# A change to a kernel

A Trainium2 kernel in Tile. Each change is traced through the code before it is run; then its result is given, and at the end why.

## The inputs

The reference program's inputs, by name, type and shape:

~~~text
x: float32 [1, 4096, 512]
ctx_1024: float32 [1, 3202, 512]
itok_BxS2_4_31999: int32 [1, 3202]
ctxb_2048x64: float32 [1, 3202, 64]
L0_xattn_A: float32 [64, 64]
L0_xattn_Bmat: float32 [512, 64]
L0_xattn_Cmat: float32 [64, 512]
L0_xattn_W_in: float32 [512, 512]
L0_xattn_b_in: float32 [512]
L0_xattn_W_qkv: float32 [1536, 512]
L0_xattn_b_qkv: float32 [1536]
L0_xattn_W_o: float32 [512, 512]
L0_xattn_b_o: float32 [512]
L0_xattn_W_prog: float32 [512, 64]
L0_xattn_b_prog: float32 [512]
L0_xattn_g1: float32 [512]
L0_xattn_beta1: float32 [512]
L0_xattn_g2: float32 [512]
L0_xattn_beta2: float32 [512]
~~~

## The kernel

This version passes the check below.

~~~python
from contextlib import ExitStack
import concourse.bass as bass
import concourse.tile as tile
from concourse import mybir
from concourse.masks import make_identity
from concourse._compat import with_exitstack
F32 = mybir.dt.float32
BF16 = mybir.dt.bfloat16
I32 = mybir.dt.int32
AF = mybir.ActivationFunctionType
ALU = mybir.AluOpType
AX = mybir.AxisListType
PSUM = bass.MemoryType.PSUM
DRAM = bass.MemoryType.DRAM
T, S2, H, NH, HD, NS = 4096, 3202, 512, 8, 64, 64
P = 128
NC = H // P
NCH = 26
CK = 124
NDC = NCH // 2
GC = 4
QB = 512
NQB = T // QB
NT = QB // P
QU = QB // 2
LAG = 3
EPS = 1e-5
L = 16
LT = 8
PRE = 2 * LT
NCK = T // L // 2
TOL = 2.0**-21
def keys(c):
    return CK if c < GC else CK - 1
def key0(c):
    return c * (CK - 1) + min(c, GC)
@with_exitstack
def xattn_ssm_kernel(
    ctx: ExitStack,
    tc: tile.TileContext,
    x: bass.AP,
    ctx_in: bass.AP,
    ctxb: bass.AP,
    at: bass.AP,
    bmat: bass.AP,
    cmat: bass.AP,
    w_in: bass.AP,
    b_in: bass.AP,
    wqkv_t: bass.AP,
    b_qkv: bass.AP,
    wo_t: bass.AP,
    b_o: bass.AP,
    wprog_t: bass.AP,
    b_prog: bass.AP,
    g1: bass.AP,
    beta1: bass.AP,
    g2: bass.AP,
    beta2: bass.AP,
    out: bass.AP,
):
    nc = tc.nc
    dram = ctx.enter_context(tc.tile_pool(name="dram", bufs=1, space=DRAM))
    x1d = dram.tile([T, H], F32, name="x1d")
    kd = dram.tile([NC, NDC, P, 2 * CK], F32, name="kd")
    vd = dram.tile([NC, NDC, CK, 2, P], F32, name="vd")
    const = ctx.enter_context(tc.tile_pool(name="const", bufs=1))
    u = const.tile([P, L, NCK], F32, name="u")
    END = NCK - QU // L
    nc.gpsimd.memset(u[NS:, :, END:], 0.0)
    ident = const.tile([P, P], F32, name="ident")
    make_identity(nc, ident)
    zeros = const.tile([P, H], BF16, name="zeros")
    nc.gpsimd.memset(zeros, 0.0)
    ones = const.tile([P, HD], F32, name="ones")
    nc.vector.memset(ones, 1.0)
    neg_half = const.tile([P, 1], F32, name="neg_half")
    nc.gpsimd.memset(neg_half, -0.5)
    g1s = const.tile([P, NC], F32, name="g1s")
    be1s = const.tile([P, NC], F32, name="be1s")
    g2s = const.tile([P, NC], F32, name="g2s")
    be2s = const.tile([P, NC], F32, name="be2s")
    bqkv = const.tile([P, 3 * NC], F32, name="bqkv")
    wc = const.tile([P, NC, NS], F32, name="wc")
    bu = const.tile([P, 1], F32, name="bu")
    rowb = const.tile([P, H], F32, name="rowb")
    modb = const.tile([P, H], F32, name="modb")
    a_t = const.tile([P, P], F32, name="a_t")
    nc.vector.memset(a_t, 0.0)
    actx = ctx.enter_context(ExitStack())
    kv = actx.enter_context(tc.tile_pool(name="kv", bufs=1))
    wq = kv.tile([P, NC, H], F32, name="wq")
    wo = kv.tile([P, NC, H], F32, name="wo")
    ln = actx.enter_context(tc.tile_pool(name="ln", bufs=2))
    def normalize(xt, n, name, later=False, pool=None):
        pool = pool or ln
        st = pool.tile([P, nc.vector.BN_STATS_DIM], F32, tag="st", name=f"st_{name}")
        nc.vector.bn_stats(st[:n], xt[:n])
        mv = pool.tile([P, nc.vector.BN_AGGR_DIM], F32, tag="mv", name=f"mv_{name}")
        nc.vector.bn_aggr(mv[:n], st[:n])
        ve = pool.tile([P, 1], F32, tag="ve", name=f"ve_{name}")
        nc.gpsimd.tensor_scalar(ve[:n], mv[:n, 1:2], EPS, None, ALU.add)
        rstd = pool.tile([P, 1], F32, tag="rstd", name=f"rstd_{name}")
        nc.gpsimd.tensor_tensor(rstd[:n], ve[:n], neg_half[:n], ALU.pow)
        nmr = pool.tile([P, 1], F32, tag="nmr", name=f"nmr_{name}")
        nc.gpsimd.tensor_scalar(
            nmr[:n], mv[:n, 0:1], rstd[:n], -1.0, ALU.mult, ALU.mult
        )
        def scaled():
            xh = pool.tile([P, H], F32, tag="xh", name=f"xh_{name}")
            nc.scalar.activation(
                xh[:n], xt[:n], AF.Identity, bias=nmr[:n], scale=rstd[:n]
            )
            return xh
        return scaled if later else scaled()
    def transposes(pool, tag, xh, n, name):
        tp = pool.tile([P, NC, P], F32, tag=tag, name=f"tp_{name}")
        for c in range(NC):
            nc.tensor.transpose(
                tp[:, c, :n], xh[:n, c * P : (c + 1) * P], ident[:n, :n]
            )
        return tp[:, :, :n]
    xp_ = actx.enter_context(tc.tile_pool(name="xp", bufs=2))
    xnp = actx.enter_context(tc.tile_pool(name="xnp", bufs=2))
    qp = actx.enter_context(tc.tile_pool(name="qp", bufs=6))
    ps_m = actx.enter_context(tc.tile_pool(name="ps_m", bufs=2, space=PSUM))
    qt = {}
    def queries(Q, fetched=None):
        xns = []
        for half in range(2):
            xn = xnp.tile([P, NC, QU], F32, tag="xn", name=f"xn_{Q}_{half}")
            xns.append(xn)
            for t in range(NT // 2):
                r = Q * QB + half * QU + t * P
                if fetched:
                    xt = fetched[:, half * (NT // 2) + t, :]
                else:
                    xt = xp_.tile([P, H], F32, tag="x", name=f"x_{r}", bufs=3)
                    nc.sync.dma_start(xt, x[r : r + P, :])
                    yield False
                scaled = normalize(xt, P, f"x{r}", later=True)
                yield False
                yield False
                xh = scaled()
                yield False
                tp = transposes(ps_m, "m", xh, P, f"x{r}")
                yield True
                nc.scalar.copy(xn[:, :, t * P : (t + 1) * P], tp)
                yield False
                yield False
        for hp in range(NC):
            pq = ps_m.tile([P, 512], F32, tag="m", name=f"pq_{Q}_{hp}")
            for half in range(2):
                for i in range(NC):
                    nc.tensor.matmul(
                        pq[:, half * QU : (half + 1) * QU],
                        wq[:, i, hp * P : (hp + 1) * P],
                        xns[half][:, i, :],
                        start=(i == 0),
                        stop=(i == NC - 1),
                    )
            yield True
            t = qp.tile([P, QB], F32, tag="q", name=f"q_{Q}_{hp}")
            nc.scalar.activation(
                t, pq, AF.Identity, bias=bias[:, hp : hp + 1], scale=HD**-0.5
            )
            qt[Q, hp] = t
            yield False
    prep = ExitStack()
    kps = prep.enter_context(tc.tile_pool(name="kps", bufs=2, space=PSUM))
    wp = prep.enter_context(tc.tile_pool(name="wkv", bufs=1))
    cin = prep.enter_context(tc.tile_pool(name="cin", bufs=3))
    ctp = prep.enter_context(tc.tile_pool(name="cT", bufs=2))
    wsrc = wqkv_t.rearrange("(c p) o -> p c o", p=P)
    bias = const.tile([P, 3 * NC], F32, name="bias")
    wk = wp.tile([P, NC, H], F32, name="wk")
    wv = wp.tile([P, NC, H], F32, name="wv")
    raw = [wp.tile([P, NC, H], F32, name=f"raw_{k}") for k in "qkv"]
    def fetch_w(k, queue, part=slice(0, NC)):
        queue.dma_start(raw[k][:, part], wsrc[:, part, k * H : (k + 1) * H])
    def gain(k, w):
        for i in range(NC):
            nc.vector.tensor_scalar(
                w[:, i, :], raw[k][:, i, :], g1s[:, i : i + 1], None, ALU.mult
            )
    def shift(k):
        pr = ps_m.tile([P, 512], F32, tag="m", name=f"pr_{k}")
        for i in range(NC):
            nc.tensor.matmul(
                pr[0:1, :], be1s[:, i : i + 1], raw[k][:, i, :],
                start=(i == 0), stop=(i == NC - 1),
            )
        yield
        row = wp.tile([1, H], F32, name=f"shift_{k}")
        nc.vector.tensor_copy(row, pr[0:1, :])
        yield
        pb = ps_m.tile([P, 512], F32, tag="m", name=f"pb_{k}")
        for o in range(NC):
            nc.tensor.matmul(
                pb[:, o : o + 1], row[:, o * P : (o + 1) * P], ones[0:1, 0:1],
                start=True, stop=True,
            )
        yield
        nc.vector.tensor_tensor(
            bias[:, k * NC : (k + 1) * NC],
            pb[:, :NC],
            bqkv[:, k * NC : (k + 1) * NC],
            ALU.add,
        )
        yield
    def side():
        fetch_w(0, nc.scalar)
        yield from shift(2)
        win = wp.tile([P, NC, H], F32, name="win")
        nc.scalar.dma_start(win, w_in.rearrange("(c p) i -> p c i", p=P))
        bm = wp.tile([P, NC, NS], F32, name="bm")
        nc.scalar.dma_start(bm, bmat.rearrange("(c p) s -> p c s", p=P))
        bi = wp.tile([P, NC], F32, name="bi")
        nc.scalar.dma_start(bi, b_in)
        gain(0, wq)
        yield from shift(0)
        cb = wp.tile([P, S2 // P, NS], F32, name="cb")
        a = S2 // P * P
        nc.scalar.dma_start(cb, ctxb[:a, :].rearrange("(p c) d -> p c d", p=P))
        cb2 = wp.tile([S2 - a, NS], F32, name="cb2")
        nc.scalar.dma_start(cb2, ctxb[a:, :])
        x0 = wp.tile([P, NT, H], F32, name="x0")
        yield
        nc.vector.tensor_scalar(bias[:, :NC], bias[:, :NC], HD**-0.5, None, ALU.mult)
        nc.scalar.dma_start(rowb, b_o.rearrange("(a h) -> a h", a=1).to_broadcast([P, H]))
        nc.scalar.dma_start(modb, b_prog.to_broadcast([P, H]))
        wp_t = wp.tile([NS, H], F32, name="wp_t")
        nc.scalar.dma_start(wp_t, wprog_t)
        for k in (0, NS):
            nc.scalar.dma_start(a_t[k : k + NS, k : k + NS], at)
        yield
        nc.scalar.dma_start(wo, wo_t.rearrange("(c p) o -> p c o", p=P))
        pw = ps_m.tile([P, 512], F32, tag="m", name="pw")
        for c in range(NC):
            nc.tensor.matmul(
                pw[:NS, :], bm[:, c, :], win[:, c, :], start=(c == 0), stop=(c == NC - 1)
            )
        yield
        wct = wp.tile([NS, H], F32, name="wct")
        nc.vector.tensor_copy(wct, pw[:NS, :])
        yield
        pt = ps_m.tile([P, NC, P], F32, tag="m", name="pt")
        for i in range(NC):
            nc.tensor.transpose(
                pt[:, i, :NS], wct[:, i * P : (i + 1) * P], ident[:NS, :NS]
            )
        yield
        wcr = wp.tile([P, NC, NS], F32, name="wcr")
        nc.vector.tensor_copy(wcr, pt[:, :, :NS])
        for i in range(NC):
            nc.vector.tensor_scalar(
                wc[:, i, :], wcr[:, i, :], g2s[:, i : i + 1], None, ALU.mult
            )
        yield
        pb = ps_m.tile([P, 512], F32, tag="m", name="pb")
        for c in range(NC):
            nc.tensor.matmul(
                pb[:NS, 0:1], bm[:, c, :], bi[:, c : c + 1], start=(c == 0), stop=False
            )
        for i in range(NC):
            nc.tensor.matmul(
                pb[:NS, 0:1], wcr[:, i, :], be2s[:, i : i + 1], start=False, stop=(i == NC - 1)
            )
        yield
        for k in (0, NS):
            nc.vector.tensor_copy(bu[k : k + NS], pb[:NS, 0:1])
        sums = wp.tile([P, NS], F32, name="sums")
        nc.vector.tensor_reduce(sums, cb.rearrange("p c d -> p d c"), AX.X, ALU.add)
        nc.scalar.dma_start(x0, x[:QB, :].rearrange("(t p) h -> p t h", p=P))
        yield
        pm = ps_m.tile([P, 512], F32, tag="m", name="pm")
        for i, t in enumerate((sums, cb2)):
            n = t.shape[0]
            nc.tensor.matmul(
                pm[:NS, 0:1], t, ones[:n, 0:1], start=(i == 0), stop=(i == 1)
            )
        yield
        nc.vector.tensor_scalar(a_t, a_t, 0.5, None, ALU.mult)
        mean = wp.tile([NS, 1], F32, name="mean")
        nc.vector.tensor_scalar(mean, pm[:NS, 0:1], 1.0 / S2, None, ALU.mult)
        yield
        for dst, terms in (
            (modb, [(mean, wp_t)]),
            (rowb, [(bias[:, 2 * NC + c : 2 * NC + c + 1], wo[:, c, :]) for c in range(NC)]),
        ):
            pr = ps_m.tile([P, 512], F32, tag="m", name="pr")
            for i, (left, right) in enumerate(terms):
                nc.tensor.matmul(
                    pr, left.to_broadcast([left.shape[0], P]), right,
                    start=(i == 0), stop=(i == len(terms) - 1),
                )
            yield
            nc.vector.tensor_tensor(dst, pr, dst, ALU.add)
            yield
        yield from queries(0, x0)
    cxs, xhs, cts = {}, {}, {}
    def load_chunk(c):
        if c < NCH:
            n = keys(c)
            xt = cin.tile([CK, H], F32, tag="cx", name=f"cx_{c}", bufs=8)
            nc.sync.dma_start(xt[:n], ctx_in[key0(c) : key0(c) + n, :])
            cxs[c] = xt
    def norm_chunk(c):
        if c < NCH:
            xhs[c] = normalize(cxs.pop(c), keys(c), f"c{c}", pool=cin)
    def turn_chunk(c):
        if c < NCH:
            g, n = c // GC, keys(c)
            if c % GC == 0:
                cts[g] = ctp.tile([P, NC, GC * CK], F32, tag="ct", name=f"ct_{g}")
            o = key0(c) - key0(g * GC)
            copy = nc.vector.tensor_copy if c % 2 else nc.scalar.copy
            copy(cts[g][:, :, o : o + n], transposes(kps, "t", xhs.pop(c), n, f"c{c}"))
    with tc.manual_schedule():
        load_chunk(0)
        nc.scalar.dma_start(g1s, g1)
        fetch_w(2, nc.scalar, slice(0, NC // 2))
        fetch_w(2, nc.sync, slice(NC // 2, NC))
        load_chunk(1)
        load_chunk(2)
        fetch_w(1, nc.scalar)
        load_chunk(3)
        for t, src in ((be1s, beta1), (bqkv, b_qkv), (g2s, g2), (be2s, beta2)):
            nc.sync.dma_start(t, src)
        for c in range(4, 7):
            load_chunk(c)
        norm_chunk(0)
        turn_chunk(0)
        gain(2, wv)
        norm_chunk(1)
        turn_chunk(1)
        norm_chunk(2)
        work = side()
        first = shift(1)
        for c in range(NCH):
            load_chunk(c + 7)
            norm_chunk(c + 3)
            g, n = c // GC, keys(c)
            ct, o = cts[g], key0(c) - key0(g * GC)
            pv = kps.tile([P, 512], F32, tag="v", name=f"pv_{c}")
            for i in range(NC):
                nc.tensor.matmul(
                    pv[:n, :H],
                    ct[:, i, o : o + n],
                    wv[:, i, :],
                    start=(i == 0),
                    stop=(i == NC - 1),
                )
            turn_chunk(c + 2)
            vs = cin.tile([CK, NC, P], F32, tag="vs", name=f"vs_{c}")
            nc.scalar.copy(vs[:n], pv[:n, :H])
            nc.sync.dma_start(
                vd[:, c // 2, :n, c % 2, :].rearrange("h p d -> p h d"), vs[:n]
            )
            if c < GC:
                if c == 1:
                    gain(1, wk)
                for _ in range((0, 1, 1, 2)[c]):
                    next(first)
            else:
                next(work, None)
            if c % GC < GC - 1 and c < NCH - 1:
                continue
            n_g = o + n
            for hp in range(NC):
                pk = kps.tile([P, 512], F32, tag="k", name=f"pk_{g}_{hp}")
                for i in range(NC):
                    nc.tensor.matmul(
                        pk[:, :n_g],
                        wk[:, i, hp * P : (hp + 1) * P],
                        ct[:, i, :n_g],
                        start=(i == 0),
                        stop=(i == NC - 1),
                    )
                ks = cin.tile([P, GC * CK], F32, tag="ks", name=f"ks_{g}_{hp}")
                nc.scalar.activation(
                    ks[:, :n_g], pk[:, :n_g], AF.Identity, bias=bias[:, NC + hp : NC + hp + 1]
                )
                for b in range(g * GC, c + 1, 2):
                    m, k = 2 * keys(b), key0(b) - key0(g * GC)
                    nc.sync.dma_start(kd[hp, b // 2, :, :m], ks[:, k : k + m])
                for _ in range(2 if g > 1 else 1):
                    next(work, None)
        left = sum(1 for _ in work)
        assert left == 0, left
    prep.close()
    lctx = ctx.enter_context(ExitStack())
    ps_s = lctx.enter_context(tc.tile_pool(name="ps_s", bufs=2, space=PSUM))
    ps_b = lctx.enter_context(tc.tile_pool(name="ps_b", bufs=1, space=PSUM))
    ps_o = lctx.enter_context(tc.tile_pool(name="ps_o", bufs=1, space=PSUM))
    accp = actx.enter_context(tc.tile_pool(name="accp", bufs=2))
    op = actx.enter_context(tc.tile_pool(name="op", bufs=6))
    small = actx.enter_context(tc.tile_pool(name="small", bufs=2))
    kp = lctx.enter_context(tc.tile_pool(name="kp", bufs=NDC))
    sp_ = lctx.enter_context(tc.tile_pool(name="sp_", bufs=NDC + LAG + 4))
    o_t = {}
    def scores(w, c):
        n, q = keys(2 * c), w["q"]
        s = ps_s.tile([P, 2, 2, QU], F32, tag="s", name=f"s_{w['name']}_{c}")
        for b in range(2):
            for a in range(2):
                r = slice(a * HD, (a + 1) * HD)
                nc.tensor.matmul(
                    s[:n, a, b, :],
                    kts[(*w["at"][:2], c)][r, b * n : (b + 1) * n],
                    q[r],
                    start=True,
                    stop=True,
                )
        t = sp_.tile([CK, 2, 2, QU], F32, tag="s", name=f"p_{w['name']}_{c}")
        w["s"][c] = t
        w.setdefault("ps", {})[c] = s
        nc.scalar.copy(t[:n], s[:n])
    def running(w, c):
        n, s = keys(2 * c), w["ps"].pop(c)
        if c == 0:
            w["top"] = w["s"][0]
            return
        before = w["top"]
        if c == 1:
            w["top"] = accp.tile([CK, 2, 2, QU], F32, tag="top", name=f"top_{w['name']}")
        nc.vector.tensor_tensor(w["top"][:n], s[:n], before[:n], ALU.max)
    def maximum(w):
        m = small.tile([P, 2, 2], F32, tag="m", name=f"m_{w['name']}")
        tps = []
        for t in range(2):
            tp = ps_m.tile([P, 2, 2, CK], F32, tag="m", name=f"tt_{w['name']}_{t}")
            tps.append(tp)
            for a in range(2):
                for b in range(2):
                    nc.tensor.transpose(
                        tp[:, a, b, :],
                        w["top"][:, a, b, t * P : (t + 1) * P],
                        ident[:CK, :CK],
                    )
        yield
        for t in range(2):
            nc.vector.tensor_reduce(
                m[:, t, :], tps[t].rearrange("p a b k -> p a (b k)"), AX.X, ALU.max
            )
        yield
        mb = ps_b.tile([P, 2, QU], F32, tag="b", name=f"mb_{w['name']}")
        w["mb"] = mb
        for t in range(2):
            for a in range(2):
                nc.tensor.transpose(
                    mb[:CK, a, t * P : (t + 1) * P],
                    m[:, t, a : a + 1].to_broadcast([P, CK]),
                    ident,
                )
    def subtract(w, c):
        n, t = keys(2 * c), w["s"][c]
        nc.vector.tensor_tensor(
            t[:n],
            t[:n],
            w["mb"][:n].unsqueeze(2).to_broadcast([n, 2, 2, QU]),
            ALU.subtract,
        )
    def weights(w, c):
        n, t = keys(2 * c), w["s"][c]
        nc.scalar.activation(t[:n], t[:n], AF.Exp)
        if w["last"] and c in PE_SUMS:
            return
        before = w.get("acc")
        if before is None:
            w["acc"] = t
            return
        if c == 1:
            w["acc"] = accp.tile([CK, 2, 2, QU], F32, tag="acc", name=f"acc_{w['name']}")
        nc.gpsimd.tensor_tensor(w["acc"][:n], t[:n], before[:n], ALU.add)
    def product(w, c):
        n, t = keys(2 * c), w["s"].pop(c)
        if c == 0:
            w["po"] = ps_o.tile([P, 2, QU], F32, tag="o", name=f"po_{w['name']}")
        for b in range(2):
            for a in range(2):
                nc.tensor.matmul(
                    w["po"][a * HD : (a + 1) * HD, 0, :],
                    vts[(*w["at"][:2], c)][:n, b, a * HD : (a + 1) * HD],
                    t[:n, a, b, :],
                    start=(c == 0 and b == 0),
                    stop=(c == NDC - 1 and b == 1),
                )
        if w["last"] and c in PE_SUMS:
            if c == PE_SUMS[0]:
                w["pd"] = ps_m.tile([P, 512], F32, tag="m", name=f"pd_{w['name']}")
            sums(w["pd"], t, n, c == PE_SUMS[0], False)
    def sums(pd, t, n, start, stop):
        for b in range(2):
            for a in range(2):
                nc.tensor.matmul(
                    pd[a * HD : (a + 1) * HD, :QU],
                    ones[:n],
                    t[:n, a, b, :],
                    start=(start and b == 0),
                    stop=(stop and b == 1),
                )
    def finish_last(w):
        Q, hp, half = w["at"]
        o = op.tile([P, QU], F32, tag="o", name=f"o_{Q}_{hp}_{half}", bufs=12)
        o_t[Q, hp, half] = o
        nc.scalar.copy(o, w["po"][:, 0, :])
        sums(w["pd"], w["acc"], CK, False, True)
        yield
        rd = op.tile([P, QU], F32, tag="rd", name="rd_last", bufs=1)
        for t in range(2):
            nc.vector.reciprocal(
                rd[:, t * P : (t + 1) * P], w["pd"][:, t * P : (t + 1) * P]
            )
            if t == 0:
                yield
        nc.vector.tensor_tensor(o, o, rd, ALU.mult)
        yield
    def finish(w):
        Q, hp, half = w["at"]
        name = w["name"]
        o = op.tile([P, QU], F32, tag="o", name=f"o_{Q}_{hp}_{half}", bufs=12)
        o_t[Q, hp, half] = o
        nc.scalar.copy(o, w["po"][:, 0, :])
        acc = w["acc"]
        both = accp.tile([CK, 2, QU], F32, tag="both", name=f"both_{name}", bufs=1)
        nc.gpsimd.tensor_tensor(both, acc[:, :, 0, :], acc[:, :, 1, :], ALU.add)
        yield False
        yield False
        pd = ps_m.tile([P, 2, 2, CK], F32, tag="m", name=f"pd_{name}")
        for t in range(2):
            for a in range(2):
                nc.tensor.transpose(
                    pd[:, t, a, :], both[:, a, t * P : (t + 1) * P], ident[:CK, :CK]
                )
        yield True
        rd = small.tile([P, 2, 2], F32, tag="rd", name=f"rd_{name}")
        nc.vector.tensor_reduce(rd, pd, AX.X, ALU.add)
        nc.vector.reciprocal(rd, rd)
        wide = op.tile([P, 2, 2, HD], F32, tag="rd", name=f"wide_{name}", bufs=1)
        nc.scalar.copy(wide, rd.unsqueeze(3).to_broadcast([P, 2, 2, HD]))
        yield False
        yield False
        rb = ps_m.tile([P, 512], F32, tag="m", name=f"rb_{name}")
        for t in range(2):
            nc.tensor.transpose(
                rb[:, t * P : (t + 1) * P],
                wide[:, t].rearrange("p a d -> p (a d)"),
                ident,
            )
        yield True
        nc.vector.tensor_tensor(o, o, rb[:, :QU], ALU.mult)
        yield False
    def project(Q, tiles=range(NT), wait=0):
        for _ in range(wait):
            yield False
        for t in tiles:
            r = Q * QB + t * P
            xt = xp_.tile([P, H], F32, tag="x", name=f"xr_{r}", bufs=3)
            nc.sync.dma_start(xt, x[r : r + P, :])
            yield False
            nc.gpsimd.tensor_tensor(xt, xt, rowb, ALU.add)
            pa = ps_m.tile([P, H], F32, tag="m", name=f"pa_{r}")
            for c in range(NC):
                nc.tensor.matmul(
                    pa,
                    o_t[Q, c, t // 2][:, t % 2 * P : (t % 2 + 1) * P],
                    wo[:, c, :],
                    start=(c == 0),
                    stop=(c == NC - 1),
                )
            yield True
            x1 = xp_.tile([P, H], F32, tag="x1", name=f"x1_{r}")
            nc.vector.tensor_tensor(x1, pa, xt, ALU.add)
            scaled = normalize(x1, P, f"y{r}", later=True)
            nc.gpsimd.tensor_tensor(xt, x1, modb, ALU.add)
            yield False
            yield False
            yield False
            xh = scaled()
            yield False
            nc.sync.dma_start(x1d[r : r + P, :], xt)
            tp = transposes(ps_m, "m", xh, P, f"y{r}")
            yield True
            xn = xp_.tile([P, NC, P], F32, tag="xn2", name=f"xn2_{r}", bufs=1)
            nc.scalar.copy(xn, tp)
            yield False
            yield False
            half, c0 = divmod(r // L, NCK)
            hs = slice(half * NS, (half + 1) * NS)
            pu = ps_m.tile([P, P], F32, tag="m", name=f"pu_{r}")
            for c in range(NC):
                nc.tensor.matmul(
                    pu[hs], wc[:, c, :], xn[:, c, :], start=(c == 0), stop=(c == NC - 1)
                )
            yield True
            nc.vector.tensor_scalar(
                u[hs, :, c0 : c0 + P // L].rearrange("s j c -> s c j"),
                pu[hs].rearrange("s (c j) -> s c j", j=L),
                bu[hs],
                2.0,
                ALU.add,
                ALU.mult,
            )
            yield False
    kts, vts = {}, {}
    def load_k(i, c):
        Q, hp, half = units[i]
        if half == 0 or Q == NQB - 1:
            t = kp.tile([P, 2 * CK], F32, tag="k", name=f"k_{Q}_{hp}_{half}_{c}")
            n = 2 * keys(2 * c)
            nc.sync.dma_start(t[:, :n], kd[hp, c, :, :n])
            kts[Q, hp, c] = t
    def load_v(i, c):
        Q, hp, half = units[i]
        if half == 0 or Q == NQB - 1:
            t = kp.tile([CK, 2, P], F32, tag="v", name=f"v_{Q}_{hp}_{half}_{c}")
            n = keys(2 * c)
            nc.sync.dma_start(t[:n], vd[hp, c, :n])
            vts[Q, hp, c] = t
    units = [(Q, hp, half) for Q in range(NQB - 1) for hp in range(NC) for half in range(2)]
    units += [(NQB - 1, hp, half) for half in range(2) for hp in range(NC)]
    steps = [(i, c) for i in range(len(units)) for c in range(NDC)]
    AHEAD, AHEAD_V = 5, 10
    VL = 2
    TO = 0
    PE_SUMS = range(2, NDC, 2)
    ws, first, rest = {}, [], []
    held = {}
    def at(k):
        if 0 <= k < len(steps):
            return ws[steps[k][0]], steps[k][1]
    def background(more=True):
        for k, g in enumerate((first, rest)):
            for again in range(2):
                if not g or not (more or held.get(k)):
                    break
                was = held.get(k)
                held[k] = next(g[0], None)
                if held[k] is None:
                    g.pop(0)
                    continue
                if not was:
                    break
    x1r = x1d.rearrange("(v c j) o -> v j c o", v=2, j=L)
    outr = out.rearrange("(v c j) o -> v j c o", v=2, j=L)
    counts = (NCK, END)
    sv, rows, xl = {}, {}, []
    LAST = T - QU
    def fetch(j):
        if j not in rows:
            rows[j] = sp_.tile([P, 2, H], F32, tag="s", name=f"row_{j}")
        for v, n in enumerate(counts):
            nc.sync.dma_start(rows[j][:n, v, :], x1r[v, j, :n])
    def last_fetch():
        for g in range(2):
            r = LAST + g * P
            t = xp_.tile([P, H], F32, tag="x", name=f"xr_{r}", bufs=3)
            nc.sync.dma_start(t, x[r : r + P, :])
            xl.append(t)
        t = qp.tile([P, QB], F32, tag="q", name="c2")
        for k in (0, NS):
            nc.sync.dma_start(t[k : k + NS], cmat)
        sv["c2"] = t
        one = sp_.tile([P, 8, NCK], F32, tag="s", name="scan_1")
        sv["th"] = [one[:, i, :] for i in range(2)]
        sv["h"] = [one[:, 2 + i, :] for i in range(3)]
        sv["s"] = [one[:, 5 + i, :] for i in range(2)]
        sv["ok"] = one[:, 7, :]
        two = sp_.tile([P, 1024], F32, tag="s", name="scan_2")
        at_ = 0
        for name, n in (
            ("end0", NCK + 1), ("end1", NCK + 1), ("ul", PRE + 1 + P), ("hw", P), ("hl", P),
            ("sl", P + 1), ("df", NCK), ("thl", P // LT), ("st", P // LT),
            ("top", 1), ("bad", 1), ("badl", 1),
        ):
            sv[name] = two[:, at_ : at_ + n]
            at_ += n
        assert at_ <= 1024
        for g in range(2):
            nc.gpsimd.tensor_tensor(xl[g], xl[g], rowb, ALU.add)
    def terms(q, start):
        z = sv["z"][:, q % 2]
        if q:
            nc.tensor.matmul(z, a_t, u[:, 4 * q - 1 : 4 * q + 3, :], start=True, stop=True)
            return
        if start is not None:
            nc.tensor.matmul(z[:, 0, :], a_t, start, start=True, stop=True)
        nc.tensor.matmul(
            z[:, 1:, :], a_t, u[:, :3, :], start=start is None, stop=True,
            skip_group_check=True,
        )
    def sweep(start, end, fill=0):
        before = None
        for j in range(L):
            if j == 0:
                terms(0, start)
            h = sv["h"][j % 3]
            z = sv["z"][:, j // 4 % 2, j % 4, :]
            if before is not None:
                nc.tensor.matmul(z, a_t, before, start=False, stop=True, skip_group_check=True)
            if j % 4 == 1 and j + 4 < L:
                terms(j // 4 + 1, None)
            elif fill:
                for _ in range(fill):
                    nc.tensor.matmul(
                        sv["fill"], zeros[:, :P], zeros, start=True, stop=True
                    )
            if j == 0 and start is None:
                nc.vector.memset(h, 0.0)
            else:
                th = sv["th"][j % 2]
                nc.scalar.activation(th, z, AF.Tanh, scale=0.5)
                nc.vector.scalar_tensor_tensor(h, th, 1.0, z, ALU.add, ALU.mult)
            before = h
            if j < L - 1:
                yield j, h
        nc.vector.tensor_tensor(end[:, 1:], h, u[:, L - 1, :], ALU.add)
        nc.vector.tensor_copy(end[NS:, 0:1], end[:NS, NCK : NCK + 1])
        yield j, h
    def states(j, h):
        s = sv["s"][j % 2]
        nc.gpsimd.tensor_tensor(s, h, u[:, j, :], ALU.add)
        return s
    def products(j, s):
        for v, n in enumerate(counts):
            r = slice(v * NS, (v + 1) * NS)
            nc.tensor.matmul(sv["py"][j % 2][v], s[r, :], sv["c2"][r], start=True, stop=True)
    def outputs(j):
        py, t, y = sv["py"][j % 2], rows[j], sv["y"][:, j % 2, :]
        n = counts[1]
        if j % 3 < 2:
            nc.scalar.activation(y, py[1], AF.Copy, scale=0.5)
            nc.gpsimd.tensor_tensor(t[:n, 1, :], y[:n], t[:n, 1, :], ALU.add)
        for v in range(1 if j % 3 < 2 else 2):
            nc.vector.scalar_tensor_tensor(
                t[: counts[v], v, :], py[v][: counts[v]], 0.5, t[: counts[v], v, :],
                ALU.mult, ALU.add,
            )
        nc.sync.dma_start(outr[0, j], t[:, 0, :])
        nc.sync.dma_start(outr[1, j, :n], t[:n, 1, :])
    def largest(new):
        top = sv["top"]
        nc.vector.tensor_reduce(top, new, AX.X, ALU.max, apply_absolute_value=True)
        nc.vector.tensor_scalar(top, top, TOL, None, ALU.mult)
    def differ(new, old, n, bad):
        top, df, ok = sv["top"], sv["df"][:, :n], sv["ok"][:, :n]
        nc.vector.tensor_tensor(df, new, old, ALU.subtract)
        nc.vector.tensor_scalar(ok, df, top, None, ALU.is_le)
        nc.vector.tensor_scalar(df, df, -1.0, None, ALU.mult)
        nc.vector.tensor_scalar(df, df, top, None, ALU.is_le)
        nc.vector.tensor_tensor(ok, ok, df, ALU.mult)
        nc.vector.tensor_reduce(bad, ok, AX.X, ALU.add, negate=True)
        nc.vector.tensor_scalar(bad, bad, float(n), None, ALU.add)
    def main_scan():
        ends = sv["end0"], sv["end1"]
        sv["z"] = ps_s.tile([P, 2, 4, NCK], F32, tag="s", name="z")
        for end in ends:
            nc.vector.memset(end[:NS, 0:1], 0.0)
        n = PRE + 1 - L
        nc.vector.tensor_copy(sv["ul"][:NS, :n], u[NS:, L - n :, END - 2])
        nc.vector.tensor_copy(sv["ul"][:NS, n : PRE + 1], u[NS:, :, END - 1])
        yield
        for _ in sweep(None, ends[1], 2):
            yield
        s = None
        for j, h in sweep(ends[1][:, :NCK], ends[0]):
            if j:
                products(j - 1, s)
            s = states(j, h)
            if j > 1:
                outputs(j - 2)
            yield
        products(L - 1, s)
        largest(ends[0][:, 1:])
        outputs(L - 2)
        yield
        differ(ends[0][:, 1:], ends[1][:, 1:], NCK, sv["bad"])
        yield
        outputs(L - 1)
        yield
    def last_products(cs):
        for c in cs:
            for g in range(2):
                nc.tensor.matmul(
                    sv["py"][0][g], o_t[NQB - 1, c, 1][:, g * P : (g + 1) * P], wo[:, c, :],
                    start=(c == 0), stop=(c == NC - 1),
                )
    def last_rows(w):
        yield from finish_last(w)
        last_products([NC - 1])
        yield
        tiles = range(2)
        x1s, scaled, tps, pus = [], [], [], []
        ul, hw, hl, sl, th = (sv[k] for k in ("ul", "hw", "hl", "sl", "thl"))
        def x1_(g):
            x1 = xp_.tile([P, H], F32, tag="x1", name=f"x1_l{g}")
            x1s.append(x1)
            nc.vector.tensor_tensor(x1, sv["py"][0][g], xl[g], ALU.add)
        def turn(g):
            tps.append(transposes(ps_m, "m", xhs[g], P, f"yl{g}"))
        xns = [sv["xn"][:, g, :].rearrange("p (c k) -> p c k", c=NC) for g in tiles]
        def steps_(g):
            pu = ps_m.tile([P, P], F32, tag="m", name=f"pu_l{g}")
            pus.append(pu)
            for c in range(NC):
                nc.tensor.matmul(
                    pu[g * NS : (g + 1) * NS], wc[:, c, :], xns[g][:, c, :],
                    start=(c == 0), stop=(c == NC - 1),
                )
        def kept(g):
            hs = slice(g * NS, (g + 1) * NS)
            nc.vector.tensor_scalar(
                ul[hs, PRE + 1 :], pus[g][hs], bu[hs], 2.0, ALU.add, ALU.mult
            )
        xhs = []
        x1_(0)
        yield
        scaled.append(normalize(x1s[0], P, "yl0", later=True))
        yield
        x1_(1)
        yield
        xhs.append(scaled[0]())
        scaled.append(normalize(x1s[1], P, "yl1", later=True))
        yield
        turn(0)
        yield
        xhs.append(scaled[1]())
        nc.scalar.copy(xns[0], tps[0])
        yield
        turn(1)
        steps_(0)
        yield
        nc.scalar.copy(xns[1], tps[1])
        kept(0)
        nc.vector.tensor_copy(ul[NS:, : PRE + 1], ul[:NS, P:])
        yield
        steps_(1)
        for g in tiles:
            nc.gpsimd.tensor_tensor(xl[g], x1s[g], modb, ALU.add)
            nc.sync.dma_start(x1d[LAST + g * P : LAST + (g + 1) * P, :], xl[g])
        yield
        kept(1)
        zl = ps_m.tile([P, PRE // LT + 1, P], F32, tag="m", name="zl")
        for i in range(PRE // LT + 1):
            nc.tensor.matmul(
                zl[:, i, :], a_t, ul[:, i * LT : i * LT + P], start=(i == 0), stop=True,
                skip_group_check=True,
            )
        yield
        before = None
        for t in range(PRE + LT):
            i, j = divmod(t, LT)
            z = zl[:, i, j::LT]
            if before is not None:
                nc.tensor.matmul(z, a_t, before, start=False, stop=True, skip_group_check=True)
            h = (hl if i == PRE // LT else hw)[:, j::LT]
            nc.scalar.activation(th, z, AF.Tanh, scale=0.5)
            nc.vector.scalar_tensor_tensor(h, th, 1.0, z, ALU.add, ALU.mult)
            if t == PRE:
                nc.vector.tensor_tensor(sv["st"], hw[:, LT - 1 :: LT], ul[:, PRE :: LT][:, : P // LT], ALU.add)
            before = h
            yield
        nc.vector.tensor_tensor(sl[:, 1:], hl, ul[:, PRE + 1 :], ALU.add)
    def last_outputs(name):
        sl = sv["sl"]
        for g in range(2):
            hs = slice(g * NS, (g + 1) * NS)
            py = ps_m.tile([P, H], F32, tag="m", name=f"py_{name}_{g}")
            sv["pyl", g] = py
            nc.tensor.matmul(py, sl[hs, 1:], sv["c2"][hs], start=True, stop=True)
        if name == "a":
            neighbours()
            largest(sl[:, : P : LT])
        for g, queue in enumerate((nc.sync, nc.scalar)):
            nc.vector.scalar_tensor_tensor(
                xl[g], sv["pyl", g], 0.5, xl[g], ALU.mult, ALU.add
            )
            queue.dma_start(out[LAST + g * P : LAST + (g + 1) * P, :], xl[g])
    def neighbours():
        sl = sv["sl"]
        nc.vector.tensor_copy(sl[:NS, 0:1], sv["end0"][NS:, END : END + 1])
        nc.vector.tensor_copy(sl[NS:, 0:1], sl[:NS, P:])
    LAST_AT = {2: 0, 3: 1, 12: 2}
    scan = main_scan()
    mxs = []
    with tc.manual_schedule():
        for g in range(AHEAD):
            load_k(*steps[g])
        ended = made = None
        for slot in range(0, len(steps) + NDC + LAG + 3, 2):
            both = slot, slot + 1
            for g in both:
                b = g - NDC - LAG
                if g + AHEAD < len(steps):
                    load_k(*steps[g + AHEAD])
                if 0 <= b + AHEAD_V < len(steps):
                    load_v(*steps[b + AHEAD_V])
                if g < len(steps):
                    i, c = steps[g]
                    Q, hp, half = units[i]
                    if c == 0:
                        ws[i] = dict(
                            name=f"{Q}_{hp}_{half}", at=units[i], s={}, last=i == len(units) - 1,
                            q=qt[Q, hp][:, half * QU : (half + 1) * QU],
                        )
                        if (hp, half) == (1, 1) and Q + 1 < NQB:
                            rest.append(queries(Q + 1))
            def sub_(*which):
                for g in [both[x] for x in which] if which else both:
                    if at(g - NDC - LAG):
                        subtract(*at(g - NDC - LAG))
            def S_():
                for g in both:
                    if at(g):
                        scores(*at(g))
                    k = g - len(steps)
                    if k == 0:
                        assert not rest
                        last_fetch()
                    if k == 1:
                        next(scan)
                        yb = ps_s.tile([P, 2, H], F32, tag="s", name="py")
                        sv["py"] = [[yb[:, v, :] for v in range(2)]]
                    if k in LAST_AT:
                        last_products([LAST_AT[k]])
            def max_(*which):
                for g in [both[x] for x in which] if which else both:
                    if at(g):
                        running(*at(g))
            def exp_(*which, off=0):
                for g in [both[x] for x in which] if which else both:
                    if at(g - NDC - LAG - off):
                        weights(*at(g - NDC - LAG - off))
            def pv_():
                for g in both:
                    mul = at(g - NDC - LAG - VL)
                    if mul:
                        product(*mul)
                        if mul[1] == NDC - 1 and not mul[0]["last"]:
                            first.append(finish(mul[0]))
                            if mul[0]["at"] == (NQB - 1, NC - 1, 0):
                                rest.append(project(NQB - 1, range(NT // 2), wait=8))
                            elif mul[0]["at"][1:] == (NC - 1, 1):
                                rest.insert(0, project(mul[0]["at"][0]))
                    k = g - len(steps)
                    for j in range(2 * k - 10, 2 * k - 8):
                        if 0 <= j < L:
                            fetch(j)
            def bg_():
                background()
            def tt_():
                w = next((at(g - TO)[0] for g in both if at(g - TO) and at(g - TO)[1] == NDC - 1), None)
                if w:
                    w["max"] = maximum(w)
                    next(w["max"])
                    mxs.append(w)
            def red_():
                if mxs and mxs[0].get("st", 0) == 0 and mxs[0].get("new") != slot:
                    next(mxs[0]["max"])
                    mxs[0]["st"] = 1
            def mb_():
                if mxs and mxs[0].get("st", 0) == 1:
                    next(mxs[0]["max"], None)
                    mxs.pop(0)
            S_()
            sub_(0)
            red_()
            max_(0)
            sub_(1)
            max_(1)
            exp_()
            mb_()
            pv_()
            bg_()
            bg_()
            tt_()
        assert not first and not rest
        more = sp_.tile([P, 2, H], F32, tag="s", name="xn_l")
        sv["xn"] = more
        sv["y"] = sp_.tile([P, 2, H], F32, tag="s", name="y_l")
        sv["py"].append(
            [
                ps_b.tile([P, H], F32, tag="b", name="py_b"),
                ps_o.tile([P, H], F32, tag="o", name="py_o"),
            ]
        )
        sv["fill"] = sv["py"][1][0]
        for _ in last_rows(ws[len(units) - 1]):
            next(scan, None)
        for _ in scan:
            pass
        last_outputs("a")
        differ(sv["sl"][:, : P : LT], sv["st"], P // LT, sv["badl"])
        pbad = ps_m.tile([P, H], F32, tag="m", name="pbad")
        for i, t in enumerate((sv["bad"], sv["badl"])):
            nc.tensor.matmul(
                pbad[0:1, 0:1], t, ones[:, 0:1], start=(i == 0), stop=(i == 1)
            )
        nbad = small.tile([1, 1], I32, tag="nbad", name="nbad")
        nc.vector.tensor_copy(nbad, pbad[0:1, 0:1])
    n = nc.values_load(nbad[0:1, 0:1], min_val=0, max_val=P * (NCK + P // LT))
    with tc.If(n > 0):
        e = sv["end0"]
        with tc.For_i(0, 2 * NCK, 1):
            for _ in sweep(e[:, :NCK], e):
                pass
        for j, h in sweep(e[:, :NCK], e):
            fetch(j)
            products(j, states(j, h))
            outputs(j)
        nc.vector.tensor_copy(sv["sl"][:NS, 0:1], e[NS:, END : END + 1])
        with tc.For_i(0, 2 * P // LT, 1):
            sl, th, h = sv["sl"], sv["thl"], sv["hw"][:, : P // LT]
            for j in range(LT):
                z = sv["z"][:, j // 4, j % 4, : P // LT]
                nc.tensor.matmul(z, a_t, sl[:, j : j + P - LT + 1 : LT], start=True, stop=True)
                nc.scalar.activation(th, z, AF.Tanh, scale=0.5)
                nc.vector.scalar_tensor_tensor(h, th, 1.0, z, ALU.add, ALU.mult)
                nc.vector.tensor_tensor(
                    sl[:, 1 + j : 2 + j + P - LT : LT],
                    h,
                    sv["ul"][:, PRE + 1 + j : PRE + 2 + j + P - LT : LT],
                    ALU.add,
                )
            nc.vector.tensor_copy(sl[NS:, 0:1], sl[:NS, P:])
        for g in range(2):
            nc.sync.dma_start(xl[g], x1d[LAST + g * P : LAST + (g + 1) * P, :])
        last_outputs("r")
def _columns(a):
    return a.reshape(-1, P).T
_L = "L0_xattn_"
_INS = [
    ("x", lambda a: a[0]),
    ("ctx_1024", lambda a: a[0]),
    ("ctxb_2048x64", lambda a: a[0]),
    (_L + "A", lambda a: a.T),
    (_L + "Bmat", None),
    (_L + "Cmat", None),
    (_L + "W_in", None),
    (_L + "b_in", _columns),
    (_L + "W_qkv", lambda a: a.T),
    (_L + "b_qkv", _columns),
    (_L + "W_o", lambda a: a.T),
    (_L + "b_o", None),
    (_L + "W_prog", lambda a: a.T),
    (_L + "b_prog", lambda a: a.reshape(1, -1)),
    (_L + "g1", _columns),
    (_L + "beta1", _columns),
    (_L + "g2", _columns),
    (_L + "beta2", _columns),
]
def kernel(**inputs):
    import numpy as _np
    import concourse.bacc as _bacc
    import concourse.tile as _tile
    from concourse import mybir as _mybir
    from concourse.bass_utils import run_bass_kernel_spmd as _run
    nc = _bacc.Bacc("TRN2", target_bir_lowering=False, num_devices=1)
    arrays, args = {}, []
    for name, lay in _INS:
        a = _np.asarray(inputs[name])
        a = _np.ascontiguousarray(lay(a) if lay else a)
        arrays[f"in_{name}_dram"] = a
        args.append(
            nc.dram_tensor(
                f"in_{name}_dram", a.shape, _mybir.dt.from_np(a.dtype), kind="ExternalInput"
            ).ap()
        )
    args.append(nc.dram_tensor("out_dram", (T, H), F32, kind="ExternalOutput").ap())
    with _tile.TileContext(nc) as tc:
        xattn_ssm_kernel(tc, *args)
    r = _run(nc, [arrays], core_ids=[0])
    return r.results[0]["out_dram"].reshape(1, T, H)
~~~

## The check

Each version is built for the chip and then run in the instruction-level simulator with its race detector on. The run must end, and the outputs must be finite and agree with the reference within bounds. A version can fail by a data race, a semaphore race, a deadlock, NaN or inf, wrong values, a read of memory that it has not written, or a refusal by the build. The simulator fills memory that was never written with NaN and refuses most reads of bytes that still belong to an earlier tile. Tile gives a tile its slot at its first write; tiles of one tag take their slots in the order in which the code first writes them, while other ready work may be reordered; a deadlock over slots is found when the kernel is built.

## Change 1, to the kernel above

~~~diff
--- before.py
+++ after.py
@@ -946,34 +946,39 @@
                     for j in range(2 * k - 10, 2 * k - 8):
                         if 0 <= j < L:
                             fetch(j)
-            def bg_():
-                background()
-            def tt_():
-                w = next((at(g - TO)[0] for g in both if at(g - TO) and at(g - TO)[1] == NDC - 1), None)
+            def unit_end(p, d):
+                x = at(slot - 2 * d + p)
+                return x[0] if x and x[1] == NDC - 1 else None
+            def bg_(*free):
+                background(more=not any(unit_end(*f) for f in free))
+            def tt_(p, d):
+                w = unit_end(p, d)
                 if w:
                     w["max"] = maximum(w)
                     next(w["max"])
-                    mxs.append(w)
-            def red_():
-                if mxs and mxs[0].get("st", 0) == 0 and mxs[0].get("new") != slot:
-                    next(mxs[0]["max"])
-                    mxs[0]["st"] = 1
-            def mb_():
-                if mxs and mxs[0].get("st", 0) == 1:
-                    next(mxs[0]["max"], None)
-                    mxs.pop(0)
+            def red_(p, d):
+                w = unit_end(p, d)
+                if w:
+                    next(w["max"])
+            def mb_(p, d):
+                w = unit_end(p, d)
+                if w:
+                    next(w["max"], None)
             S_()
             sub_(0)
-            red_()
+            tt_(1, 1)
+            mb_(1, 2)
+            red_(0, 1)
             max_(0)
             sub_(1)
             max_(1)
+            red_(1, 1)
             exp_()
-            mb_()
             pv_()
             bg_()
-            bg_()
-            tt_()
+            bg_((0, 0), (1, 0))
+            mb_(0, 1)
+            tt_(0, 0)
         assert not first and not rest
         more = sp_.tile([P, 2, H], F32, tag="s", name="xn_l")
         sv["xn"] = more
~~~

### Trace

1. The diff, hunk by hunk.
 - `unit_end(p, d)` is new: it looks up step `slot - 2*d + p` and returns its unit if that step is the unit's last (`NDC - 1` = 12).
 - `bg_(*free)` passes `more=False` when a named step of this slot ends a unit. This touches the generators that use PSUM tag "m" (`ps_m`, 2 bufs).
 - `tt_`, `red_`, `mb_` take (p, d) and lose `mxs` and `st`. They drive the generator `maximum`: two "m" banks, tile `m` in `small`, and `mb` in `ps_b` (1 buf).
 - Call order: `tt_(1,1)`, `mb_(1,2)` and `red_(0,1)` follow `sub_(0)`; `red_(1,1)` follows `max_(1)`; `mb_(0,1)` and `tt_(0,0)` close the slot. The second background call gets `(0,0),(1,0)`.
 No shape, semaphore or pool size changes.

2. Which steps end a unit: unit i ends at step 13i+12. Even i gives an even step, so p=0 in slot E=13i+12. Odd i gives p=1 in slot E=13i+11. Ends are 13 steps apart, so calls for different units at d=0, 1 and 2 never fall together in one slot in a conflicting way.

3. Does every generator get its three advances once, in order?
 - Unit 0 (E=12): slot 12 ends with `tt_(0,0)`; slot 14 runs `red_(0,1)`, later `mb_(0,1)`.
 - Unit 1 (E=24): slot 26 runs `tt_(1,1)`, then `red_(1,1)`; slot 28 runs `mb_(1,2)`.
 - Unit 63: step 831, E=830; slot 832 runs tt and red, slot 834 runs mb. The loop reaches slot 850.
 `at` bounds k on both sides, so slot 0 with k=-1 gives None. The third advance ends the generator, and `next(w["max"], None)` absorbs that. `w["max"]` exists before each red and mb.

4. Is `w["mb"]` set and written before the first subtract? Subtract of step k runs at g=k+16.
 - Unit 0 starts at g=16, `sub_(0)` of slot 16; mb is issued at the end of slot 14.
 - Unit 1 starts at step 13, g=29, `sub_(1)` of slot 28; `mb_(1,2)` sits between `sub_(0)` and `sub_(1)` there.
 - Unit 63: step 819, g=835, `sub_(1)` of slot 834, likewise after mb.
 Each time the write stands above the read in the code, so Tile adds the read-after-write wait.

5. Does the single `ps_b` buffer cycle?
 - Unit 1's mb needs unit 0's released. Unit 0's last subtract is step 12 at g=28, `sub_(0)` of slot 28, directly above `mb_(1,2)`.
 - Unit 2 ends at 38 (even). Its mb closes slot 40; unit 1's last subtract, step 25 at g=41, is `sub_(1)` of slot 40, above it.
 So PE waits only on Vector work written earlier. The older order put odd units' mb one slot sooner, ahead of that last subtract; the new placement removes that forward wait. No cycle.

6. Does the maximum's input exist at tt? For p=0, `max_` of slot E ran before the slot's end. For p=1, slot E's `max_(1)` precedes slot E+2. The next unit's `top` is first written at c=1, in `max_(1)` of slot E+2 for odd i, after tt has been issued; the tag has 2 bufs, so it does not need the buffer tt reads. The Trainium skill's VectorE page warns that even a same-engine read-after-write needs a wait; Tile emits these from tile accesses, and every access here goes through a tile.

7. Can tt, which takes both "m" banks, starve on a held tile? In an ending slot the second background call has `more=False`, yet `not (more or held.get(k))` still lets a held generator advance. After True the next token is False in `queries`, `project` and `finish`, and that advance issues the evacuating copy or arithmetic. Then `more` is False and `held` is False, so the inner loop breaks.
 - p=0: tt follows at once, and red in slot E+2 comes before any `bg_`.
 - p=1: between that drain and tt stand only the `load_k` and `load_v` calls, `S_` and `sub_(0)`, which take no "m" tile. `red_(1,1)` comes before `pv_` and `bg_`.
 No "m" tile is requested between tt and red. The last unit's `pd` (tag "m") is first written at product c=2, step 821+18=839, slot 838, well after red in 832.

8. Does PE, between tt and red, depend on later Vector work? For p=1, Vector runs `max_(0)`, `sub_(1)`, `max_(1)`, then red. The max reads scores issued in `S_` above tt, and the subtract reads the previous unit's mb. Red then needs tt, which waits only on drained banks and `top`. This ends without a cycle.

9. Is lost background time enough to leave a `qt` key missing?
 - `project` costs 8 calls per tile, about 33. It enters at offset 17 of a block of 104 steps and, at one call per step, ends near 52.
 - `queries` costs 6 calls for each of 4 tiles plus about 5, so 29; appended at offset 39, it starts near 53 and ends near 82.
 - Four ending slots fall in this range (offsets 51, 64, 77, 90), at most one call each: about 86, below 104. `qt[Q, hp]` is found.

10. Do the asserts hold? The final `project(NQB - 1, ...)` is appended at offset 69 (slot 68 of the block). It needs 8 waiting calls plus about 18. Slots 68 to 102 offer 36 calls, less 3 for ends at 77, 90 and 103: 33 against about 26. `assert not rest` in slot 832 holds. The last `finish`, for unit 62, starts at offset 108 (slot 836) and needs 6 calls; slots remain to 850.

11. Does project read an `o` not yet scaled? `finish` takes 6 calls. The project starting alongside unit 8Q+7's finish reads half 0 at call 2; that half's last finish began 13 steps earlier, so at least 12 calls ago. Half 1 is read near call 18. Both reads stay below the scaling multiply, even with a lost call.

12. Tail order: `last_fetch` and `next(scan)` now precede the last tt in slot 832. They use `sp_`, `qp`, `xp_` and vector copies of `u`, whose projected rows are finished by step 10. `py` takes `ps_s`, whose score tiles of steps 830 and 831 were released by copy and max in slot 830. The extra `ps_b` tile `py_b` comes after the loop, past the last subtract. No new dependency closes a loop.

13. Weighing: nothing above reaches a fault. The riskiest new access is unit i's mb in the one `ps_b` buffer for odd i, squeezed between two subtracts; it is closed by `sub_(0)` above `mb_(1, 2)` and `sub_(1)` below it. The "m" banks are closed by `bg_((0, 0), (1, 0))`. The forecast is that the version passes, with leftover risk in the unseen scheduler.

Verdict before the run: it passes the check (chance of passing: 93 in 100).

### Result

The version passed the check.

## Why change 1 passed

A near version deadlocked:

~~~text
DeadlockException: Deadlock detected!
Tile mb_1_0_1_4004 (needed by I-4005, InstMatmult from kernel.py::450) is waiting for a slot of tag 'b' of pool 'ps_b' (bufs=1); all of that tag's slots are held by mb_1_0_0_3728.
If the tiles on a line above must be live at the same time, raise bufs= for their tag or give some of them another tag.
  line 1071, in kernel: with _tile.TileContext(nc) as tc:
~~~

From that version to this one:

~~~diff
--- before.py
+++ after.py
@@ -947,33 +947,37 @@
                         if 0 <= j < L:
                             fetch(j)
-            ending = any(at(g - TO) and at(g - TO)[1] == NDC - 1 for g in both)
-            def bg_(last=0):
-                background(more=not (last and ending))
-            def tt_():
-                w = next((at(g - TO)[0] for g in both if at(g - TO) and at(g - TO)[1] == NDC - 1), None)
+            def unit_end(p, d):
+                x = at(slot - 2 * d + p)
+                return x[0] if x and x[1] == NDC - 1 else None
+            def bg_(*free):
+                background(more=not any(unit_end(*f) for f in free))
+            def tt_(p, d):
+                w = unit_end(p, d)
                 if w:
                     w["max"] = maximum(w)
                     next(w["max"])
-                    mxs.append(w)
-            def red_():
-                if mxs and mxs[0].get("st", 0) == 0 and mxs[0].get("new") != slot:
-                    next(mxs[0]["max"])
-                    mxs[0]["st"] = 1
-            def mb_():
-                if mxs and mxs[0].get("st", 0) == 1:
-                    next(mxs[0]["max"], None)
-                    mxs.pop(0)
+            def red_(p, d):
+                w = unit_end(p, d)
+                if w:
+                    next(w["max"])
+            def mb_(p, d):
+                w = unit_end(p, d)
+                if w:
+                    next(w["max"], None)
             S_()
             sub_(0)
+            tt_(1, 1)
+            mb_(1, 2)
+            red_(0, 1)
             max_(0)
             sub_(1)
             max_(1)
-            red_()
+            red_(1, 1)
             exp_()
-            mb_()
             pv_()
             bg_()
-            bg_(1)
-            tt_()
+            bg_((0, 0), (1, 0))
+            mb_(0, 1)
+            tt_(0, 0)
         assert not first and not rest
         more = sp_.tile([P, 2, H], F32, tag="s", name="xn_l")
~~~

The fragile place is the single `ps_b` buffer. An odd unit's `mb` cannot start until the previous unit's last subtract has released the old one. `mb_(1, 2)` stands below `sub_(0)`, which issues exactly that subtract: for unit 9 (`1_0_1`) both fall in slot 132, where `sub_(0)` handles step 116, unit 8's last.

The near version issued that `mb` in slot 130, one slot ahead of the subtract. The message names this pair: `mb_1_0_1_4004` waits for the slot held by `mb_1_0_0_3728`.

The rest of the cycle is not in the message; a recount of calls makes it likely. Slot 128 ends unit 9, so `bg_(1)` lost its second call there. In slot 130 `project(0)` then issued its second tile's `pa` matmuls behind the waiting `mb` on PE, and `x1 = pa + xt` on Vector, ahead of slot 132's subtract. PE waits for the subtract, the subtract for the add, the add for PE.

The original kernel also issued this `mb` early. There `more` was always true, so `pa` came in slot 128, ahead of `mb`.

The rule, from code and message: with `bufs=1`, nothing issued between the new tile's first write and the old tile's last read may make that read depend on work behind the write.

On a chip. No chip run of this version is shown, and a pass in the simulator leaves that open.

The trace in hindsight. The forecast was right. Step 5 decided it: it set unit 0's last subtract in slot 28 directly above `mb_(1,2)` and noted that the older order put `mb` ahead of it. It did not ask why the old order still passed.

Step 9 is false in "Four ending slots fall in this range (offsets 51, 64, 77, 90)": a run from offset 53 to 82 holds two, 64 and 77, so the end is about 84; the bound of 104 still holds.

Steps 5 and 8 rest on `tc.manual_schedule()` keeping the code's order per engine, which is not printed. The pass settles, for the build and the simulator, the doubts on `ps_b`, the two "m" banks and the shifted background calls.

To carry over. When a change drops or shifts background calls around a one-buffer PSUM tag, list what each engine receives between the new tile's first write and the old tile's last read. An early write that was harmless can deadlock once a PE-then-Vector pair slides into that gap.
